# A change to a kernel

A Trainium2 kernel in raw Bass. Each change is traced through the code before it is run; then its result is given, and at the end why.

## The inputs

The reference program's inputs, by name, type and shape:

~~~text
x: float32 [6250, 256]
src: int32 [100000]
dst: int32 [100000]
L0_gnn_Wq: float32 [256, 256]
L0_gnn_bq: float32 [256]
L0_gnn_Wk: float32 [256, 256]
L0_gnn_bk: float32 [256]
L0_gnn_Wv: float32 [256, 256]
L0_gnn_bv: float32 [256]
L0_gnn_Wo: float32 [256, 256]
L0_gnn_bo: float32 [256]
L0_gnn_W1: float32 [256, 512]
L0_gnn_b1: float32 [512]
L0_gnn_W2: float32 [512, 256]
L0_gnn_b2: float32 [256]
L0_gnn_bn1_g: float32 [256]
L0_gnn_bn1_b: float32 [256]
L0_gnn_bn2_g: float32 [256]
L0_gnn_bn2_b: float32 [256]
L1_gnn_w1: float32 [256, 512]
L1_gnn_b1: float32 [512]
L1_gnn_eps1: float32 []
L1_gnn_w2: float32 [512, 512]
L1_gnn_b2: float32 [512]
L1_gnn_eps2: float32 []
L1_gnn_w3: float32 [512, 256]
L1_gnn_b3: float32 [256]
L1_gnn_eps3: float32 []
~~~

## The kernel

This version passes the check below. Parts that the changes do not touch are left out, as marked.

~~~python
import concourse.bass as bass
from concourse import mybir
from contextlib import ExitStack
import itertools
from collections import namedtuple
F32 = mybir.dt.float32
F32R = mybir.dt.float32r
BF16 = mybir.dt.bfloat16
I32 = mybir.dt.int32
ALU = mybir.AluOpType
ACT = mybir.ActivationFunctionType
AX = mybir.AxisListType
N = 6250
E = 100000
D = 256
# ... lines 16 to 19 left out
P = 128
NB = 125
BLOCKS = N // NB
PAIRS = BLOCKS // 2
# ... lines 24 to 26 left out
T = 17
# ... lines 28 to 42 left out
ROWS = CAP // ROW
FAR = 1.0e6
OV = 32
CHUNK = NB
CHUNKS_G = 5
# ... lines 48 to 53 left out
PIECE = 4
HIGH = -4096
WAIT_REGISTERS = itertools.count()
def wait_apart(engine, sem, value, least):
    if not isinstance(value, int):
        held = engine.alloc_register(f"wait_value{next(WAIT_REGISTERS)}")
        engine.reg_mov(held, value)
        value = engine.snap(held, min_val=1, max_val=1 << 20)
    engine.wait_ge(sem, least)
    engine.wait_ge(sem, value)
class InOrder:
    def __init__(self, engine, sem):
        self.engine, self.sem, self.n = engine, sem, 0
    def step(self, instruction):
        self.n += 1
        instruction.then_inc(self.sem, 1)
        self.engine.wait_ge(self.sem, self.n)
    def restart(self):
        if self.n:
            self.engine.sem_clear(self.sem)
        self.n = 0
def build(nc, x, src, dst, Wq, bq, Wk, bk, Wv, bv, Wo, bo, W1, b1, W2, b2, g1, be1, g2, be2,
# ... lines 76 to 82 stand in the diff
    pairs = nc.dram_tensor("pair_records", (E // ROW + ROWS, 2 * ROW), F32).ap()
    adjacency = nc.dram_tensor("adjacency", (DENSE, P, BLOCKS * NB), BF16).ap()
    spare = nc.dram_tensor("spare", (16, P), F32).ap()
    spare_rows = iter(range(16))
    with ExitStack() as ctx:
# ... lines 88 to 124 stand in the diff
        wo_sb = early_sb("wo_sb", [P, 2, D])
        wf1_sb = early_sb("wf1_sb", [P, 2, DFF])
        wf2_sb = early_sb("wf2_sb", [P, 4, D])
        def phase_semaphores(phase):
            taken = []
            def clear():
                nc.clear_and_free_semaphores(taken)
                nc.all_engine_barrier()
            def sem(name):
                taken.append(nc.alloc_semaphore(name))
                return taken[-1]
            phase.callback(clear)
            return sem
        def first_store(engine, stored):
            n = next(spare_rows)
            engine.dma_start(spare[n:n + 1, :], identity[0:1, :]).then_inc(stored, 16)
        def block_rows(table, b):
            return table[bass.ds(b * NB, NB), :]
        def node_columns(k, b):
            return hT[:, k, bass.ds(b * NB, NB)]
# ... lines 145 to 164 left out
            def piece(at, n):
                return arena[0:EP, at:at + n]
# ... lines 167 to 459 left out
            def pair(name):
                return [sem(f"{name}{s}") for s in range(2)]
            def tiles(name, shape):
                return [phase.enter_context(nc.sbuf_tensor(f"{name}{s}", shape, F32)) for s in range(2)]
            x_loaded, x_used = pair("x_loaded"), pair("x_used")
            var_ready, std_ready = sem("var_ready"), sem("std_ready")
# ... lines 466 to 468 left out
            x_sb, norm, row = tiles("x_sb", [NB, D]), tiles("norm", [NB, D]), tiles("row", [NB, TW])
            hTs, qk = tiles("hTs", [P, 2, NB]), tiles("qk", [NB, 2 * D])
            six, two = tiles("six", [NB, 6]), tiles("two", [NB, 2])
            std, head_sum = tiles("std", [NB, 1]), tiles("head_sum", [NB, HEADS])
# ... lines 473 to 475 left out
            def _(sp):
                with sp.Fori(0, PAIRS) as i:
                    for s in range(2):
                        sp.wait_ge(x_used[s], i + 1)
                        sp.dma_start(x_sb[s][:, :], block_rows(x, 2 * i + s)).then_inc(x_loaded[s], 16)
# ... lines 481 to 555 left out
        with ExitStack() as phase:
            sem = phase_semaphores(phase)
            def pair(name):
                return [sem(f"a_{name}{s}") for s in range(2)]
            def tiles(name, shape, dt=F32):
                return [phase.enter_context(nc.sbuf_tensor(f"a_{name}{s}", shape, dt)) for s in range(2)]
# ... lines 562 to 568 left out
            node_ready, spread_ready, shifted_ready, weights_ready = (pair("node_ready"), pair("spread_ready"), pair("shifted_ready"),
# ... lines 570 to 574 left out
# ... lines 575 to 580 stand in the diff
            biasT, scanned = tiles("biasT", [HEADS, P]), tiles("scanned", [HEADS, P + 1])
            ends, ends_parts = tiles("ends", [P, T, HEADS]), tiles("ends_parts", [P, 3, T, HEADS + 1], BF16)
# ... lines 583 to 594 left out
            CHUNKS = [(c, min(c + 4, T)) for c in range(0, T, 4)]
# ... lines 596 to 604 left out
            def counters(engine, name):
                regs = [engine.alloc_register(f"{name}{s}") for s in range(2)]
                for r in regs:
                    engine.reg_mov(r, 0)
                return regs
            def count_of(engine, reg):
                return engine.snap(reg, min_val=0, max_val=MOST)
# ... lines 612 to 1046 left out
        with ExitStack() as phase:
            sem = phase_semaphores(phase)
            def pair(name):
                return [sem(f"f_{name}{s}") for s in range(2)]
# ... lines 1051 to 1097 left out
                def rectify(s, i):
                    act.wait_ge(up_ready[s], i + 1)
                    for m in range(4):
                        act.activation(hidden[s][:, m, :], up_ps[s][m // 2][:, (m % 2) * NU:(m % 2 + 1) * NU], ACT.Relu,
                                       bias=b1T[:, m:m + 1]).then_inc(hidden_ready[s], 1)
# ... lines 1103 to 1107 left out
            def _(pe):
# ... lines 1109 to 1124 left out
                with pe.Fori(0, UNIT_PAIRS) as i:
                    up(1, i)
                    down(0, i)
# ... lines 1128 to 1250 stand in the diff
                def pair(name):
                    return [sem(f"l{n}_{name}{s}") for s in range(2)]
                def tiles(name, shape, dt=F32, count=2):
# ... lines 1254 to 1261 stand in the diff
                rows_loaded = [sem(f"l{n}_rows_loaded{r}") for r in range(2)]
                rows_cut, rows_higher, rows_lower = sem(f"l{n}_rows_cut"), sem(f"l{n}_rows_higher"), sem(f"l{n}_rows_lower")
                own_loaded, own_used = pair("own_loaded"), pair("own_used")
                onehot_ready, sums_ready, sums_read, z_ready = (pair("onehot_ready"), pair("sums_ready"), pair("sums_read"),
# ... lines 1266 to 1269 left out
                dve_order = sem(f"dve_order{6 + n}")
# ... lines 1271 to 1280 stand in the diff
                hiddenT = [piece(P, 2036 + s * 500, 4 * NB).rearrange("p (k n) -> p k n", n=NB) for s in range(2)]
                x1_sb = tiles("x1_sb", [NB, D]) if last_layer else None
# ... lines 1283 to 1301 stand in the diff
                            if 0 <= b - lag < BLOCKS:
                                stage(place(b - lag, j))
# ... lines 1304 to 1320 left out
                def counters(engine, name):
                    regs = [engine.alloc_register(f"{name}{n}_{t}") for t in range(2)]
# ... lines 1323 to 1328 stand in the diff
                    return engine.snap(reg, min_val=0, max_val=E)
                @block.sync
                def _(sp):
                    rounds, few = counters(sp, "sp_r"), counters(sp, "sp_f")
                    def load_weights():
# ... lines 1334 to 1344 left out
                    def load_records(k):
# ... lines 1346 to 1349 left out
                        with sp.Fori(lo, hi, RE) as at:
                            sp.wait_ge(round_gathered[k.t], count_of(sp, rounds[k.t]) + 1)
                            sp.dma_start(record[k.t][:, :, :].rearrange("p j c -> p (j c)"),
                                         edges[bass.ds(at, RE), :].rearrange("(p j) c -> p (j c)", j=T)).then_inc(record_loaded[k.t], 16)
                            sp.reg_add(rounds[k.t], rounds[k.t], 1)
                    def load_own(k):
                        sp.wait_ge(own_used[k.s], k.i + 1)
                        sp.dma_start(own[k.s][:, :], block_rows(table, k.b)).then_inc(own_loaded[k.s], 16)
                        if last_layer:
                            sp.wait_ge(x1_used[k.s], k.i + 1)
                            sp.dma_start(x1_sb[k.s][:, :], block_rows(x1, k.b)).then_inc(x1_loaded[k.s], 16)
                    def load_rows():
                        load_weights()
                        for m, (h0, h1) in enumerate(PIECES):
                            if m >= 2:
                                sp.wait_ge(rows_lower, m - 1)
# ... lines 1366 to 1375 stand in the diff
                            before = few_of(pool, few[k.t])
# ... lines 1377 to 1382 left out
                    def gather(k):
                        if k.dense:
                            gather_few(k)
# ... lines 1386 to 1410 stand in the diff
                            dve.wait_ge(rows_loaded[m % 2], (m // 2 + 1) * 32)
# ... lines 1412 to 1417 left out
                            dve.tensor_tensor(rows_sb[:, h0:h1, D:2 * D], taken[m % 2][:, 0:h1 - h0, :], cut[:, 0:h1 - h0, :],
                                              ALU.subtract).then_inc(rows_lower, 1)
# ... lines 1420 to 1423 left out
                    def onehot_few(k):
                        lo, hi = edge_range(dve, k)
                        with dve.Fori(lo, hi, OV) as at:
# ... lines 1427 to 1431 left out
                            dve.tensor_scalar(few_onehot[k.t][:, :], column[0:OV, 0:NB], few_relative[k.t][:, :], None,
                                              ALU.is_equal).then_inc(few_ready[k.t], 1)
                            dve.reg_add(few[k.t], few[k.t], 1)
                            order.restart()
                    def onehots(k):
# ... lines 1437 to 1440 left out
                        with dve.Fori(lo, hi, RE) as at:
                            before = count_of(dve, rounds[k.t])
# ... lines 1443 to 1466 stand in the diff
                            dve.wait_ge(stored[s], (k.i + 1) * 16)
                            order.step(dve.tensor_tensor(result[s][:, :], z[s][:, :], x1_sb[s][:, :], ALU.add))
                            dve.sem_inc(result_ready[s], 1)
                            dve.sem_inc(x1_used[s], 1)
# ... lines 1471 to 1477 stand in the diff
                        act.sem_inc(result_ready[s], 1)
# ... lines 1479 to 1481 left out
                    def mark_rows():
                        for m, (h0, h1) in enumerate(PIECES):
                            act.wait_ge(rows_cut, m + 1)
                            act.activation(rows_sb[:, h0:h1, 0:D], cut[:, 0:h1 - h0, :], ACT.Copy).then_inc(rows_higher, 1)
# ... lines 1486 to 1496 left out
                    def cast_first(k):
                        if k.dense:
                            for r in range(RING):
                                cast_part(k.u, r)
                            for r in range(RING):
                                load_part(k.u, RING + r)
# ... lines 1503 to 1513 left out
                    def rectify(k):
                        act.wait_ge(hidden_product[k.s], k.i + 1)
                        for m in range(4):
                            act.activation(hiddenT[k.s][:, m, :], hidden_ps[k.s][:, m * NB:(m + 1) * NB], ACT.Relu,
                                           bias=c1T[:, m:m + 1]).then_inc(hidden_ready[k.s], 1)
                    def store(k):
                        s = k.s
                        if not last_layer:
                            act.wait_ge(product[s], k.i + 1)
                            act.wait_ge(stored[s], (k.i + 1) * 16)
                            act.activation(result[s][:, :], product_ps[s][0:NB, 0:width], ACT.Copy).then_inc(result_ready[s], 1)
                        act.wait_ge(result_ready[s], k.i + 2)
# ... lines 1526 to 1532 stand in the diff
                        over_steps(act, [(cast_second, 0), (cast_first, -1), (store, 1)])
                    for s in range(2):
# ... lines 1535 to 1543 stand in the diff
# ... lines 1544 to 1546 left out
# ... lines 1547 to 1556 stand in the diff
# ... lines 1557 to 1563 left out
                            with pe.Fori(lo, hi, OV) as at:
# ... lines 1565 to 1567 left out
                                pe.matmul(total, few_onehot[k.t][:, :], few_rows[k.t][:, :], start=False, stop=False,
# ... lines 1569 to 1587 stand in the diff
# ... lines 1588 to 1609 left out
        def wide_layer(n, table, w):
            k_tiles = w // P
            with ExitStack() as phase:
                sem = phase_semaphores(phase)
                def pair(name):
                    return [sem(f"l{n}_{name}{s}") for s in range(2)]
                def tiles(name, shape):
                    return [phase.enter_context(nc.sbuf_tensor(f"l{n}_{name}{s}", shape, F32)) for s in range(2)]
                QUARTERS = [(0, 4), (4, 8), (8, 12), (12, T)]
                NQ = len(QUARTERS)
                record_loaded, round_gathered, quarters_used = pair("record_loaded"), pair("round_gathered"), pair("quarters_used")
                rows_gathered = [[sem(f"l{n}_rows_gathered{s}_{q}") for q in range(NQ)] for s in range(2)]
                onehot_ready, sums_ready, sums_read, z_ready = (pair("onehot_ready"), pair("sums_ready"), pair("sums_read"),
                                                                pair("z_ready"))
                own_loaded, own_used, sum_turned, zT_ready = pair("own_loaded"), pair("own_used"), pair("sum_turned"), pair("zT_ready")
                product, result_ready, stored = pair("product"), pair("result_ready"), pair("stored")
                dve_order = sem(f"dve_order{6 + n}")
                own, z = tiles("own", [NB, w]), tiles("z", [NB, w])
                zT = tiles("zT", [P, k_tiles, NB])
                result = tiles("result", [NB, D])
# ... lines 1630 to 1637 stand in the diff
                        for stage, lag in stages:
                            if 0 <= b - lag < BLOCKS:
                                stage((b - lag) % 2, j + (b - lag) // 2)
# ... lines 1641 to 1652 left out
                def counters(engine, name):
                    regs = [engine.alloc_register(f"{name}{n}_{s}") for s in range(2)]
                    for r in regs:
                        engine.reg_mov(r, 0)
                    return regs
                def count_of(engine, reg):
                    return engine.snap(reg, min_val=0, max_val=4 * BLOCKS)
# ... lines 1660 to 1751 left out
                def _(pe):
# ... lines 1753 to 1782 left out
                    def down(s, i):
# ... lines 1784 to 1787 left out
# ... lines 1788 to 1793 stand in the diff
        'L0_gnn_W1', 'L0_gnn_b1', 'L0_gnn_W2', 'L0_gnn_b2', 'L0_gnn_bn1_g', 'L0_gnn_bn1_b', 'L0_gnn_bn2_g', 'L0_gnn_bn2_b',
        'L1_gnn_w1', 'L1_gnn_b1', 'L1_gnn_eps1', 'L1_gnn_w2', 'L1_gnn_b2', 'L1_gnn_eps2', 'L1_gnn_w3', 'L1_gnn_b3', 'L1_gnn_eps3']
def kernel(**inputs):
# ... lines 1797 to 1801 left out
    for name in _INS:
# ... lines 1803 to 1806 left out
        args.append(nc.dram_tensor(f"in_{name}", a.shape, mybir.dt.from_np(a.dtype), kind="ExternalInput").ap())
# ... lines 1808 to 1811 left out
~~~

## The check

Each version is built for the chip and then run in the instruction-level simulator with its race detector on. The run must end, and the outputs must be finite and agree with the reference within bounds. A version can fail by a data race, a semaphore race, a deadlock, NaN or inf, wrong values, a read of memory that it has not written, or a refusal by the build. The simulator fills memory that was never written with NaN and refuses most reads of bytes that still belong to an earlier tile.

## Change 1, to the kernel above

~~~diff
--- before.py
+++ after.py
@@ -76,7 +76,7 @@
           w1, c1, eps1, w2, c2, eps2, w3, c3, eps3, out):
     edges = nc.dram_tensor("edge_records", (E + RE, REC), I32).ap()
     table0 = nc.dram_tensor("table0", (N, TW), F32).ap()
-    table1 = nc.dram_tensor("table1", (N, D), F32).ap()
+    table1 = nc.dram_tensor("table1", (N, 2 * D), F32R).ap()
     table2 = nc.dram_tensor("table2", (N, HID), F32).ap()
     table3 = nc.dram_tensor("table3", (N, D), F32).ap()
     x1 = nc.dram_tensor("x1", (N, D), F32).ap()
@@ -88,37 +88,37 @@
         def sb(name, shape, dt=F32):
             return ctx.enter_context(nc.sbuf_tensor(name, shape, dt))
         banks = [ctx.enter_context(nc.psum_tensor(f"bank{n}", [P, 512], F32)) for n in range(8)]
-        arena = sb("arena", [P, 2 * N])
+        columns = ctx.enter_context(ExitStack())
+        arena = columns.enter_context(nc.sbuf_tensor("arena", [P, 2 * N], F32, side="right"))
         hT = arena[:, :].rearrange("p (k n) -> p k n", k=2)
-        onehot = [sb(f"onehot{s}", [P, T, NB]) for s in range(2)]
         record = [sb(f"record{s}", [P, T, REC], I32) for s in range(2)]
         relative = [sb(f"relative{s}", [P, T]) for s in range(2)]
         identity = sb("identity", [P, P])
-        identity_bf = sb("identity_bf", [P, P], BF16)
         column = sb("column", [P, P])
         minus_base = sb("minus_base", [P, BLOCKS])
         zeros = sb("zeros", [P, 512], BF16)
-        end_mask = sb("end_mask", [P, T])
         eps_ln = sb("eps_ln", [P, 1])
         eps_bn = sb("eps_bn", [P, 1])
         first_edge = sb("first_edge", [1, BLOCKS + 1], I32)
         dense_ends = sb("dense_ends", [1, 2, BLOCKS], I32)
-        code_base = sb("code_base", [CHUNK, CHUNKS_G])
-        group_rows = sb("group_rows", [P, CHUNKS_G, ROWS], I32)
         moments = sb("moments", [P, 2, 2])
         gain = sb("gain", [P, 2])
         shift = sb("shift", [P, 2])
         spread = sb("spread", [P, 2])
-        boT = sb("boT", [P, 2])
-        b1T = sb("b1T", [P, 4])
         b2T = sb("b2T", [P, 2])
         bnT = sb("bnT", [P, 4, 2])
         c1T = sb("c1T", [P, 4])
         one_eps = sb("one_eps", [P, 3])
+        stats = sb("stats", [P, 2, BLOCKS, 6])
         early = ctx.enter_context(ExitStack())
         def early_sb(name, shape, dt=F32):
             return early.enter_context(nc.sbuf_tensor(name, shape, dt))
-        stats = early_sb("stats", [P, 2, BLOCKS, 6])
+        identity_bf = early_sb("identity_bf", [P, P], BF16)
+        end_mask = early_sb("end_mask", [P, T])
+        code_base = early_sb("code_base", [CHUNK, CHUNKS_G])
+        group_rows = early_sb("group_rows", [P, CHUNKS_G, ROWS], I32)
+        boT = early_sb("boT", [P, 2])
+        b1T = early_sb("b1T", [P, 4])
         scores = early_sb("scores", [NB, BLOCKS, HEADS])
         wqkv_sb = early_sb("wqkv_sb", [P, 2, 3 * D])
         bqkv_sb = early_sb("bqkv_sb", [NB, 3 * D])
@@ -575,6 +575,7 @@
             tables_ready = sem("tables_ready")
             dve_order = sem("dve_order3")
             gathered0 = [t[:, :] for t in tiles("gathered", [P, T * TW])]
+            onehot = tiles("onehot", [P, T, NB])
             onehot_bf, onehotT = tiles("onehot_bf", [P, T, P], BF16), tiles("onehotT", [NB, T, P], BF16)
             last_flag, reset, data = tiles("last_flag", [P, T]), tiles("reset", [P, HEADS, T]), tiles("data", [P, HEADS, T])
             local, bias = tiles("local", [P, HEADS, T]), tiles("bias", [P, HEADS])
@@ -1128,123 +1129,152 @@
                     up(0, i + 1)
                     down(1, i)
                 down(0, UNIT_PAIRS)
+        early.close()
+        first_rows = ctx.enter_context(ExitStack())
+        rows_first = first_rows.enter_context(nc.sbuf_tensor("rows_first", [NB, BLOCKS, 2 * D], F32R))
+        Place = namedtuple("Place", "b s i dense t u")
         with ExitStack() as phase:
             sem = phase_semaphores(phase)
             def pair(name):
                 return [sem(f"g_{name}{s}") for s in range(2)]
-            def tiles(name, shape):
-                return [phase.enter_context(nc.sbuf_tensor(f"g_{name}{s}", shape, F32)) for s in range(2)]
-            variance_ready, spread_ready = sem("g_variance"), sem("g_spread")
-            x_loaded, x_used, normed, turned = pair("x_loaded"), pair("x_used"), pair("normed"), pair("turned")
-            var_ready, std_ready = pair("var_ready"), pair("std_ready")
-            x1_ready, x1_stored, centred, h_ready, h_stored = (pair("x1_ready"), pair("x1_stored"), pair("centred"),
-                                                               pair("h_ready"), pair("h_stored"))
+            def tiles(name, shape, count=2):
+                return [phase.enter_context(nc.sbuf_tensor(f"g_{name}{s}", shape, F32)) for s in range(count)]
+            variance_ready, spread_ready, affine_ready = sem("g_variance"), sem("g_spread"), sem("g_affine")
+            x_loaded = [sem(f"g_x_loaded{u}") for u in range(4)]
+            normed, turned, stats_ready, std_ready = pair("normed"), pair("turned"), pair("stats_ready"), pair("std_ready")
+            x1_ready, centred = pair("x1_ready"), pair("centred")
+            x1_stored = [sem(f"g_x1_stored{u}") for u in range(4)]
+            h_ready, upper_cut, upper_ready, lower_ready = pair("h_ready"), pair("upper_cut"), pair("upper_ready"), pair("lower_ready")
+            rows_stored = sem("g_rows_stored")
             dve_order = sem("dve_order5")
-            x_sb, yT, x1_sb, norm, h_sb = (tiles("x_sb", [NB, D]), tiles("yT", [P, 2, NB]), tiles("x1_sb", [NB, D]),
-                                           tiles("norm", [NB, D]), tiles("h_sb", [NB, D]))
+            x_sb = tiles("x_sb", [NB, D], 4)
+            yT, x1_sb, norm, h_sb, upper = (tiles("yT", [P, 2, NB]), tiles("x1_sb", [NB, D], 4), tiles("norm", [NB, D]),
+                                            tiles("h_sb", [NB, D]), tiles("upper", [NB, D]))
             six, two, std = tiles("six", [NB, 6]), tiles("two", [NB, 2]), tiles("std", [NB, 1])
             y_ps = banks[0:2]
             block = phase.enter_context(nc.Block())
+            HEAD = 8
+            def place(b, j=0):
+                return Place(j * 4 + b, b % 2, j * 2 + b // 2, None, b % 4, j + b // 4)
+            def over_steps(engine, stages):
+                def step(b, j=0):
+                    for stage, lag in stages:
+                        if 0 <= b - lag < BLOCKS:
+                            stage(place(b - lag, j))
+                for b in range(HEAD):
+                    step(b)
+                with engine.Fori(0, (BLOCKS - HEAD) // 4) as j:
+                    for b in range(HEAD, HEAD + 4):
+                        step(b, j)
+                for b in range(BLOCKS - (BLOCKS - HEAD) % 4, BLOCKS + 7):
+                    step(b)
             @block.sync
             def _(sp):
-                with sp.Fori(0, PAIRS) as i:
-                    for s in range(2):
-                        sp.wait_ge(x_used[s], i + 1)
-                        sp.dma_start(x_sb[s][:, :], block_rows(x, 2 * i + s)).then_inc(x_loaded[s], 16)
+                def load_x(k):
+                    if not isinstance(k.b, int) or k.b >= 4:
+                        sp.wait_ge(turned[k.s], k.i)
+                    sp.dma_start(x_sb[k.t][:, :], block_rows(x, k.b)).then_inc(x_loaded[k.t], 16)
+                over_steps(sp, [(load_x, 0)])
+            @block.scalar
+            def _(act):
+                for s in range(2):
+                    act.sem_inc(x1_ready[s], 1)
+                    act.sem_inc(h_ready[s], 1)
+                    act.sem_inc(upper_ready[s], 1)
+                act.wait_ge(variance_ready, 1)
+                act.activation(spread[:, :], moments[:, :, 1], ACT.Sqrt, bias=eps_bn[:, :]).then_inc(spread_ready, 1)
+                act.wait_ge(affine_ready, 1)
+                def affine(k):
+                    act.wait_ge(turned[k.s], k.i + 1)
+                    for m in range(2):
+                        last = act.activation(yT[k.s][:, m, :], node_columns(m, k.b), ACT.Identity, bias=shift[:, m:m + 1],
+                                              scale=gain[:, m:m + 1])
+                    last.then_inc(normed[k.s], 1)
+                def keep_x1(k):
+                    act.wait_ge(turned[k.s], k.i + 2)
+                    act.wait_ge(x1_stored[k.t], (k.u + 1) * 16)
+                    if not isinstance(k.b, int) or k.b >= 4:
+                        act.wait_ge(centred[k.s], k.i)
+                    act.activation(x1_sb[k.t][:, :], y_ps[k.s][0:NB, 0:D], ACT.Copy).then_inc(x1_ready[k.s], 1)
+                def deviation(k):
+                    act.wait_ge(stats_ready[k.s], k.i + 1)
+                    act.wait_ge(centred[k.s], k.i + 1)
+                    act.activation(std[k.s][:, :], two[k.s][:, 1:2], ACT.Sqrt, bias=eps_ln[0:NB, :]).then_inc(std_ready[k.s], 1)
+                def rectify(k):
+                    act.wait_ge(centred[k.s], k.i + 2)
+                    act.wait_ge(lower_ready[k.s], k.i + 1)
+                    act.activation(h_sb[k.s][:, :], norm[k.s][:, :], ACT.Relu).then_inc(h_ready[k.s], 1)
+                def keep_upper(k):
+                    act.wait_ge(upper_cut[k.s], k.i + 1)
+                    act.activation(rows_first[:, bass.ds(k.b, 1), 0:D].rearrange("p o c -> p (o c)"), upper[k.s][:, :],
+                                   ACT.Copy).then_inc(upper_ready[k.s], 1)
+                over_steps(act, [(affine, 0), (keep_x1, 1), (deviation, 2), (rectify, 4), (keep_upper, 6)])
+            @block.tensor
+            def _(pe):
+                for s in range(2):
+                    pe.sem_inc(turned[s], 1)
+                def turn_and_add(k):
+                    pe.wait_ge(normed[k.s], k.i + 1)
+                    pe.wait_ge(x_loaded[k.t], k.u * 16 + 16)
+                    pe.wait_ge(x1_ready[k.s], k.i + 1)
+                    for m in range(2):
+                        pe.matmul(y_ps[k.s][0:NB, m * P:(m + 1) * P], yT[k.s][:, m, :], identity[:, :], start=True, stop=False)
+                        last = pe.matmul(y_ps[k.s][0:NB, m * P:(m + 1) * P], identity[0:NB, 0:NB], x_sb[k.t][:, m * P:(m + 1) * P],
+                                         start=False, stop=True)
+                    last.then_inc(turned[k.s], 1)
+                over_steps(pe, [(turn_and_add, 0)])
             @block.vector
             def _(dve):
                 order = InOrder(dve, dve_order)
                 norm_affine(dve, order, 1, UNITS, variance_ready, spread_ready)
+                dve.sem_inc(affine_ready, 1)
+                for s in range(2):
+                    dve.sem_inc(centred[s], 1)
+                    dve.sem_inc(lower_ready[s], 1)
                 order.restart()
-                for s in range(2):
-                    dve.sem_inc(x_used[s], 1)
-                    dve.sem_inc(std_ready[s], 1)
-                def affine(s, i):
-                    for m in range(2):
-                        order.step(dve.tensor_scalar(yT[s][:, m, :], node_columns(m, 2 * i + s), gain[:, m:m + 1], shift[:, m:m + 1],
-                                                     ALU.mult, ALU.add))
-                    dve.sem_inc(normed[s], 1)
+                def spread_of(k):
+                    dve.wait_ge(x1_ready[k.s], k.i + 2)
+                    order.step(dve.bn_stats(six[k.s][:, :], x1_sb[k.t][:, :]))
+                    order.step(dve.bn_aggr(two[k.s][:, :], six[k.s][:, :]))
+                    dve.sem_inc(stats_ready[k.s], 1)
+                def centre(k):
+                    dve.wait_ge(std_ready[k.s], k.i + 1)
+                    dve.wait_ge(h_ready[k.s], k.i + 1)
+                    order.step(dve.reciprocal(std[k.s][:, :], std[k.s][:, :]))
+                    order.step(dve.tensor_scalar(norm[k.s][:, :], x1_sb[k.t][:, :], two[k.s][:, 0:1], std[k.s][:, 0:1],
+                                                 ALU.subtract, ALU.mult))
+                    dve.sem_inc(centred[k.s], 1)
+                def split(k):
+                    dve.wait_ge(h_ready[k.s], k.i + 2)
+                    dve.wait_ge(upper_ready[k.s], k.i + 1)
+                    order.step(dve.tensor_scalar(upper[k.s][:, :].bitcast(I32), h_sb[k.s][:, :].bitcast(I32), HIGH, None,
+                                                 ALU.bitwise_and))
+                    dve.sem_inc(upper_cut[k.s], 1)
+                    dve.tensor_tensor(rows_first[:, bass.ds(k.b, 1), D:2 * D].rearrange("p o c -> p (o c)"), h_sb[k.s][:, :],
+                                      upper[k.s][:, :], ALU.subtract).then_inc(lower_ready[k.s], 1)
                     order.restart()
-                def residual(s, i):
-                    dve.wait_ge(turned[s], i + 1)
-                    dve.wait_ge(x_loaded[s], (i + 1) * 16)
-                    dve.wait_ge(x1_stored[s], (i + 1) * 16)
-                    order.step(dve.tensor_tensor(x1_sb[s][:, :], y_ps[s][0:NB, 0:D], x_sb[s][:, :], ALU.add))
-                    dve.sem_inc(x1_ready[s], 1)
-                    dve.sem_inc(x_used[s], 1)
-                    order.step(dve.bn_stats(six[s][:, :], x1_sb[s][:, :]))
-                    order.step(dve.bn_aggr(two[s][:, :], six[s][:, :]))
-                    dve.sem_inc(var_ready[s], 1)
-                    order.restart()
-                def centre(s, i):
-                    dve.wait_ge(std_ready[s], i + 2)
-                    dve.wait_ge(h_ready[s], i + 1)
-                    order.step(dve.reciprocal(std[s][:, :], std[s][:, :]))
-                    order.step(dve.tensor_scalar(norm[s][:, :], x1_sb[s][:, :], two[s][:, 0:1], std[s][:, 0:1],
-                                                 ALU.subtract, ALU.mult))
-                    dve.sem_inc(centred[s], 1)
-                    order.restart()
-                affine(0, 0)
-                affine(1, 0)
-                residual(0, 0)
-                with dve.Fori(0, PAIRS - 1) as i:
-                    residual(1, i)
-                    affine(0, i + 1)
-                    centre(0, i)
-                    affine(1, i + 1)
-                    residual(0, i + 1)
-                    centre(1, i)
-                residual(1, PAIRS - 1)
-                centre(0, PAIRS - 1)
-                centre(1, PAIRS - 1)
-            @block.scalar
-            def _(act):
-                for s in range(2):
-                    act.sem_inc(h_ready[s], 1)
-                act.wait_ge(variance_ready, 1)
-                act.activation(spread[:, :], moments[:, :, 1], ACT.Sqrt, bias=eps_bn[:, :]).then_inc(spread_ready, 1)
-                def deviation(s, i):
-                    act.wait_ge(var_ready[s], i + 1)
-                    act.activation(std[s][:, :], two[s][:, 1:2], ACT.Sqrt, bias=eps_ln[0:NB, :]).then_inc(std_ready[s], 1)
-                def rectify(s, i):
-                    act.wait_ge(centred[s], i + 1)
-                    act.wait_ge(h_stored[s], (i + 1) * 16)
-                    act.activation(h_sb[s][:, :], norm[s][:, :], ACT.Relu).then_inc(h_ready[s], 1)
-                deviation(0, 0)
-                with act.Fori(0, PAIRS - 1) as i:
-                    deviation(1, i)
-                    rectify(0, i)
-                    deviation(0, i + 1)
-                    rectify(1, i)
-                deviation(1, PAIRS - 1)
-                rectify(0, PAIRS - 1)
-                rectify(1, PAIRS - 1)
+                over_steps(dve, [(spread_of, 2), (centre, 3), (split, 5)])
             @block.gpsimd
             def _(pool):
-                for s in range(2):
-                    first_store(pool, x1_stored[s])
-                    first_store(pool, h_stored[s])
-                with pool.Fori(0, PAIRS) as i:
-                    for s in range(2):
-                        wait_apart(pool, x1_ready[s], i + 1, 1)
-                        pool.dma_start(block_rows(x1, 2 * i + s), x1_sb[s][:, :]).then_inc(x1_stored[s], 16)
-                        wait_apart(pool, h_ready[s], i + 2, 1)
-                        pool.dma_start(block_rows(table1, 2 * i + s), h_sb[s][:, :]).then_inc(h_stored[s], 16)
-                for s in range(2):
-                    pool.wait_ge(x1_stored[s], 16 * (PAIRS + 1))
-                    pool.wait_ge(h_stored[s], 16 * (PAIRS + 1))
-            @block.tensor
-            def _(pe):
-                with pe.Fori(0, PAIRS) as i:
-                    for s in range(2):
-                        pe.wait_ge(normed[s], i + 1)
-                        for m in range(2):
-                            last = pe.transpose(y_ps[s][0:NB, m * P:(m + 1) * P], yT[s][:, m, :], identity[:, :])
-                        last.then_inc(turned[s], 1)
-        early.close()
-        Place = namedtuple("Place", "b s i dense t u")
+                for u in range(4):
+                    first_store(pool, x1_stored[u])
+                def store_x1(k):
+                    wait_apart(pool, x1_ready[k.s], k.i + 2, 2)
+                    pool.dma_start(block_rows(x1, k.b), x1_sb[k.t][:, :]).then_inc(x1_stored[k.t], 16)
+                def store_rows(k):
+                    wait_apart(pool, upper_ready[k.s], k.i + 2, 2)
+                    wait_apart(pool, lower_ready[k.s], k.i + 2, 2)
+                    pool.dma_start(block_rows(table1, k.b), rows_first[:, bass.ds(k.b, 1), :].rearrange("p o c -> p (o c)")).then_inc(rows_stored, 16)
+                over_steps(pool, [(store_x1, 1), (store_rows, 6)])
+                for u in range(4):
+                    pool.wait_ge(x1_stored[u], 16 * (1 + (BLOCKS - u + 3) // 4))
+                pool.wait_ge(rows_stored, 16 * BLOCKS)
+        columns.close()
         def mixed_layer(n, table):
             last_layer = n == 2
+            halves = not last_layer
+            row_width = 2 * D if halves else D
+            kind = F32R if halves else F32
             k_tiles = D // P
             with ExitStack() as phase:
                 sem = phase_semaphores(phase)
@@ -1254,8 +1284,10 @@
                     return [phase.enter_context(nc.sbuf_tensor(f"l{n}_{name}{s}", shape, dt)) for s in range(count)]
                 QUARTERS = [(0, 4), (4, 8), (8, 12), (12, T)]
                 NQ = len(QUARTERS)
-                record_loaded, round_gathered, quarters_used = pair("record_loaded"), pair("round_gathered"), pair("quarters_used")
-                rows_gathered = [[sem(f"l{n}_rows_gathered{t}_{q}") for q in range(NQ)] for t in range(2)]
+                record_loaded, round_gathered = pair("record_loaded"), pair("round_gathered")
+                GATHERS = 1 if halves else 2
+                quarters_used = [sem(f"l{n}_quarters_used{g}") for g in range(GATHERS)]
+                rows_gathered = [[sem(f"l{n}_rows_gathered{g}_{q}") for q in range(NQ)] for g in range(GATHERS)]
                 part_loaded = [sem(f"l{n}_part_loaded{r}") for r in range(RING)]
                 part_cast = [sem(f"l{n}_part_cast{r}") for r in range(RING)]
                 part_used = [sem(f"l{n}_part_used{r}") for r in range(RING)]
@@ -1271,10 +1303,11 @@
                 few_loaded, few_gathered, few_ready, few_used = (pair("few_loaded"), pair("few_gathered"), pair("few_ready"),
                                                                  pair("few_used"))
                 few_record, few_relative = tiles("few_record", [OV, REC], I32), tiles("few_relative", [OV, 1])
-                few_onehot, few_rows = tiles("few_onehot", [OV, NB]), tiles("few_rows", [OV, D])
+                few_onehot, few_rows = tiles("few_onehot", [OV, NB], kind), tiles("few_rows", [OV, row_width], kind)
                 width = HID if n == 0 else D
+                work = phase.enter_context(nc.sbuf_tensor(f"l{n}_work", [P, 3036 + 2 * D], F32))
                 def piece(rows, at, n):
-                    return arena[0:rows, 2 * T * D + at:2 * T * D + at + n]
+                    return work[0:rows, at:at + n]
                 z = [piece(NB, s * D, D) for s in range(2)]
                 result = [piece(NB, 2 * D + s * HID, width) for s in range(2)]
                 zT = [piece(P, 1536 + s * 250, 2 * NB).rearrange("p (k n) -> p k n", n=NB) for s in range(2)]
@@ -1283,19 +1316,21 @@
                 weights_loaded = sem(f"l{n}_weights_loaded")
                 w1_sb, w2_sb = ((tiles("w1_sb", [P, 2, HID], F32, 1)[0], tiles("w2_sb", [P, 4, HID], F32, 1)[0]) if n == 0 else (None, None))
                 c3_sb = tiles("c3_sb", [NB, D], F32, 1)[0] if last_layer else None
-                own = tiles("own", [NB, D])
+                own = None if halves else tiles("own", [NB, D])
+                lower = [piece(NB, 3036 + s * D, D) for s in range(2)]
                 packed = tiles("packed", [P, PART, NB], BF16, RING)
                 part = tiles("part", [P, PART, NB], F32R, RING)
-                rows_sb = phase.enter_context(nc.sbuf_tensor(f"l{n}_rows", [NB, BLOCKS, 2 * D], F32R))
+                rows_sb = rows_first if halves else phase.enter_context(nc.sbuf_tensor(f"l{n}_rows", [NB, BLOCKS, 2 * D], F32R))
                 PIECES = [(h, min(h + PIECE, BLOCKS)) for h in range(0, BLOCKS, PIECE)]
-                taken = [arena[0:NB, 2 * T * D + r * PIECE * D:2 * T * D + (r + 1) * PIECE * D].rearrange("p (h c) -> p h c", c=D) for r in range(2)]
-                cut = arena[0:NB, 2 * T * D + 2 * PIECE * D:2 * T * D + 3 * PIECE * D].rearrange("p (h c) -> p h c", c=D)
-                gathered = [arena[:, t * T * D:(t + 1) * T * D].rearrange("p (j c) -> p j c", c=D) for t in range(2)]
+                taken = [piece(NB, r * PIECE * D, PIECE * D).rearrange("p (h c) -> p h c", c=D) for r in range(2)]
+                cut = piece(NB, 2 * PIECE * D, PIECE * D).rearrange("p (h c) -> p h c", c=D)
+                gathered = tiles("gathered", [P, T, row_width], kind, GATHERS)
+                onehot = tiles("onehot", [P, T, NB], kind)
                 sum_ps, turn_ps, product_ps, hidden_ps = banks[0:2], banks[2:4], banks[4:6], banks[6:8]
                 target = table2 if n == 0 else out
                 def place(b, j):
-                    u = b // 2
-                    return Place(j * 4 + b, b % 2, j * 2 + u, b % 2 == 1, u % 2, j * 2 + u)
+                    u, odd = b // 2, 1 - b % 2 if halves else b % 2
+                    return Place(j * 4 + 2 * u + odd, b % 2, j * 2 + u, odd == 1, u % 2, j * 2 + u)
                 def over_steps(engine, stages, after_first=None):
                     def step(b, j=0):
                         for stage, lag in stages:
@@ -1323,6 +1358,8 @@
                     for r in regs:
                         engine.reg_mov(r, 0)
                     return regs
+                def buffer_of(k):
+                    return 0 if halves else k.t
                 def count_of(engine, reg):
                     return engine.snap(reg, min_val=0, max_val=4 * BLOCKS)
                 def few_of(engine, reg):
@@ -1366,10 +1403,13 @@
                             for p0, p1 in ((0, 112), (112, NB)):
                                 sp.dma_start(taken[m % 2][p0:p1, 0:h1 - h0, :],
                                              table[h0 * NB:h1 * NB, :].rearrange("(h p) c -> p h c", p=NB)[p0:p1, :, :]).then_inc(rows_loaded[m % 2], 16)
-                    over_steps(sp, [(load_records, 0), (load_own, 1)], load_rows)
+                    if halves:
+                        over_steps(sp, [(load_records, 0)], load_weights)
+                    else:
+                        over_steps(sp, [(load_records, 0), (load_own, 1)], load_rows)
                 @block.gpsimd
                 def _(pool):
-                    rounds, few = counters(pool, "pool_r"), counters(pool, "pool_f")
+                    rounds, few, filled = counters(pool, "pool_r"), counters(pool, "pool_f"), counters(pool, "pool_g")
                     def gather_few(k):
                         lo, hi = edge_range(pool, k)
                         with pool.Fori(lo, hi, OV) as at:
@@ -1386,25 +1426,28 @@
                             return
                         lo, hi = edge_range(pool, k)
                         with pool.Fori(lo, hi, RE) as at:
-                            before = count_of(pool, rounds[k.t])
-                            wait_apart(pool, record_loaded[k.t], before * 16 + 16, 16)
+                            g = buffer_of(k)
+                            wait_apart(pool, record_loaded[k.t], count_of(pool, rounds[k.t]) * 16 + 16, 16)
+                            before = count_of(pool, filled[g])
                             for q, (j0, j1) in enumerate(QUARTERS):
-                                wait_apart(pool, quarters_used[k.t], before * NQ + q + 1, 1)
+                                wait_apart(pool, quarters_used[g], before * NQ + q + 1, 1)
                                 for j in range(j0, j1):
                                     pool.indirect_dma_start(
-                                        out=gathered[k.t][:, j, :], out_offset=None, in_=table,
+                                        out=gathered[g][:, j, :], out_offset=None, in_=table,
                                         in_offset=bass.IndirectOffsetOnAxis(ap=record[k.t][:, j, 0:1], axis=0),
-                                    ).then_inc(rows_gathered[k.t][q], 16)
+                                    ).then_inc(rows_gathered[g][q], 16)
                             pool.reg_add(rounds[k.t], rounds[k.t], 1)
+                            pool.reg_add(filled[g], filled[g], 1)
                     over_steps(pool, [(gather, 0)])
                 @block.vector
                 def _(dve):
                     order = InOrder(dve, dve_order)
-                    rounds, few = counters(dve, "dve_r"), counters(dve, "dve_f")
+                    rounds, few, used, seen = (counters(dve, "dve_r"), counters(dve, "dve_f"), counters(dve, "dve_g"),
+                                               counters(dve, "dve_s"))
                     for s in range(2):
                         dve.sem_inc(sums_read[s], 1)
-                        dve.sem_inc(own_used[s], 1)
                         if last_layer:
+                            dve.sem_inc(own_used[s], 1)
                             dve.sem_inc(x1_used[s], 1)
                     def split_rows():
                         for m, (h0, h1) in enumerate(PIECES):
@@ -1443,24 +1486,37 @@
                             dve.wait_ge(record_loaded[k.t], before * 16 + 16)
                             order.step(dve.tensor_scalar(relative[k.t][:, :], record[k.t][:, :, 1].bitcast(F32),
                                                          minus_base[:, bass.ds(k.b, 1)], None, ALU.add))
-                            dve.wait_ge(quarters_used[k.t], before * NQ + NQ)
+                            g = buffer_of(k)
+                            dve.wait_ge(quarters_used[g], count_of(dve, seen[k.t]) * NQ + NQ)
                             for j in range(T):
-                                last = dve.tensor_scalar(onehot[k.t][:, j, :], column[:, 0:NB], relative[k.t][:, j:j + 1], None, ALU.is_equal)
+                                last = dve.tensor_scalar(onehot[k.t][:, j, :], column[:, 0:NB], relative[k.t][:, j:j + 1], None,
+                                                         ALU.is_equal)
                             last.then_inc(onehot_ready[k.t], 1)
                             dve.reg_add(rounds[k.t], rounds[k.t], 1)
+                            dve.reg_add(used[g], used[g], 1)
+                            dve.reg_mov(seen[k.t], count_of(dve, used[g]))
                             order.restart()
                     def finish(k):
                         s = k.s
                         dve.wait_ge(sums_ready[s], k.i + 1)
                         if not last_layer:
                             dve.wait_ge(sum_turned[s], k.i + 1)
-                        dve.wait_ge(own_loaded[s], (k.i + 1) * 16)
-                        order.step(dve.scalar_tensor_tensor(z[s][:, :], own[s][:, :], one_eps[0:NB, n:n + 1],
-                                                            sum_ps[s][0:NB, 0:D], ALU.mult, ALU.add))
-                        dve.sem_inc(own_used[s], 1)
-                        if k.dense:
-                            order.step(dve.tensor_tensor(z[s][:, :], z[s][:, :], sum_ps[s][0:NB, D:2 * D], ALU.add))
-                        dve.sem_inc(sums_read[s], 1)
+                        if halves:
+                            mine = rows_sb[:, bass.ds(k.b, 1), :].rearrange("p o c -> p (o c)").bitcast(F32)
+                            dve.scalar_tensor_tensor(z[s][:, :], mine[:, 0:D], one_eps[0:NB, n:n + 1], sum_ps[s][0:NB, 0:D],
+                                                     ALU.mult, ALU.add)
+                            order.step(dve.scalar_tensor_tensor(lower[s][:, :], mine[:, D:2 * D], one_eps[0:NB, n:n + 1],
+                                                                sum_ps[s][0:NB, D:2 * D], ALU.mult, ALU.add))
+                            dve.sem_inc(sums_read[s], 1)
+                            order.step(dve.tensor_tensor(z[s][:, :], z[s][:, :], lower[s][:, :], ALU.add))
+                        else:
+                            dve.wait_ge(own_loaded[s], (k.i + 1) * 16)
+                            order.step(dve.scalar_tensor_tensor(z[s][:, :], own[s][:, :], one_eps[0:NB, n:n + 1],
+                                                                sum_ps[s][0:NB, 0:D], ALU.mult, ALU.add))
+                            dve.sem_inc(own_used[s], 1)
+                            if k.dense:
+                                order.step(dve.tensor_tensor(z[s][:, :], z[s][:, :], sum_ps[s][0:NB, D:2 * D], ALU.add))
+                            dve.sem_inc(sums_read[s], 1)
                         if last_layer:
                             order.step(dve.tensor_tensor(z[s][:, :], z[s][:, :], c3_sb[:, :], ALU.add))
                             dve.wait_ge(x1_loaded[s], (k.i + 1) * 16)
@@ -1471,7 +1527,7 @@
                         else:
                             dve.sem_inc(z_ready[s], 1)
                         order.restart()
-                    over_steps(dve, [(onehots, 0), (finish, 1)], split_rows)
+                    over_steps(dve, [(onehots, 0), (finish, 1)], None if halves else split_rows)
                 @block.scalar
                 def _(act):
                     for s in range(2):
@@ -1526,7 +1582,10 @@
                         act.dma_start(block_rows(target, k.b), result[s][:, :]).then_inc(stored[s], 16)
                     for r in range(RING):
                         load_part(0, r)
-                    mark_rows()
+                    if halves:
+                        cast_first(place(0, 0))
+                    else:
+                        mark_rows()
                     if n == 0:
                         over_steps(act, [(cast_second, 0), (cast_first, -1), (copy_turned, 1), (rectify, 2), (store, 3)])
                     else:
@@ -1535,9 +1594,10 @@
                         act.wait_ge(stored[s], 16 * (PAIRS + 1))
                 @block.tensor
                 def _(pe):
-                    rounds, few = counters(pe, "pe_r"), counters(pe, "pe_f")
+                    rounds, few, emptied = counters(pe, "pe_r"), counters(pe, "pe_f"), counters(pe, "pe_g")
+                    for g in range(GATHERS):
+                        pe.sem_inc(quarters_used[g], NQ)
                     for s in range(2):
-                        pe.sem_inc(quarters_used[s], NQ)
                         pe.sem_inc(round_gathered[s], 1)
                         pe.sem_inc(few_used[s], 1)
                         if not last_layer:
@@ -1547,10 +1607,11 @@
                     def inputs_here():
                         if not last_layer:
                             pe.wait_ge(weights_loaded, 32)
+                            return
                         pe.wait_ge(rows_higher, len(PIECES))
                         pe.wait_ge(rows_lower, len(PIECES))
                     def sums(k):
-                        total = sum_ps[k.s][0:NB, 0:D]
+                        total = sum_ps[k.s][0:NB, 0:row_width]
                         lo, hi = edge_range(pe, k)
                         pe.wait_ge(sums_read[k.s], k.i + 1)
                         if k.dense:
@@ -1569,19 +1630,21 @@
                                           skip_group_check=True).then_inc(few_used[k.t], 1)
                                 pe.reg_add(few[k.t], few[k.t], 1)
                         else:
-                            pe.matmul(total, zeros[:, 0:NB], zeros[:, 0:D], start=True, stop=True)
+                            pe.matmul(total, zeros[:, 0:NB], zeros[:, 0:row_width], start=True, stop=True)
                             with pe.Fori(lo, hi, RE) as at:
-                                before = count_of(pe, rounds[k.t])
-                                pe.wait_ge(onehot_ready[k.t], before + 1)
+                                g = buffer_of(k)
+                                pe.wait_ge(onehot_ready[k.t], count_of(pe, rounds[k.t]) + 1)
+                                before = count_of(pe, emptied[g])
                                 for q, (j0, j1) in enumerate(QUARTERS):
-                                    pe.wait_ge(rows_gathered[k.t][q], (before + 1) * (16 * (j1 - j0)))
+                                    pe.wait_ge(rows_gathered[g][q], (before + 1) * (16 * (j1 - j0)))
                                     for j in range(j0, j1):
-                                        last = pe.matmul(total, onehot[k.t][:, j, :], gathered[k.t][:, j, :], start=False,
+                                        last = pe.matmul(total, onehot[k.t][:, j, :], gathered[g][:, j, :], start=False,
                                                          stop=(j == T - 1), skip_group_check=True)
                                         if j == T - 2:
                                             last.then_inc(round_gathered[k.t], 1)
-                                    last.then_inc(quarters_used[k.t], 1)
+                                    last.then_inc(quarters_used[g], 1)
                                 pe.reg_add(rounds[k.t], rounds[k.t], 1)
+                                pe.reg_add(emptied[g], emptied[g], 1)
                         pe.matmul(sum_ps[k.s][0:NB, 0:2], zeros[:, 0:NB], zeros[:, 0:2], start=False, stop=True,
                                   skip_group_check=True).then_inc(sums_ready[k.s], 1)
                     def turn(k):
@@ -1630,8 +1693,8 @@
                 weights_loaded = sem(f"l{n}_weights_loaded")
                 w3_sb = phase.enter_context(nc.sbuf_tensor(f"l{n}_w3_sb", [P, 4, D], F32))
                 c2_sb = phase.enter_context(nc.sbuf_tensor(f"l{n}_c2_sb", [NB, HID], F32))
-                wide = phase.enter_context(nc.sbuf_tensor(f"l{n}_wide", [P, T * w], F32))
-                gathered = [arena[:, 0:T * w], wide[:, :]]
+                onehot = tiles("onehot", [P, T, NB])
+                gathered = [t[:, :] for t in tiles("gathered", [P, T * w])]
                 sum_ps, turn_ps, product_ps = banks[0:2], banks[2:4], banks[4:6]
                 def over_steps(engine, stages):
                     def step(b, j=0):
@@ -1788,6 +1851,7 @@
                         last.then_inc(product[s], 1)
                     over_steps(pe, [(rounds_of, 0), (turn, 1), (down, 2)])
         mixed_layer(0, table1)
+        first_rows.close()
         wide_layer(1, table2, HID)
         mixed_layer(2, table3)
 _INS = ['x', 'src', 'dst', 'L0_gnn_Wq', 'L0_gnn_bq', 'L0_gnn_Wk', 'L0_gnn_bk', 'L0_gnn_Wv', 'L0_gnn_bv', 'L0_gnn_Wo', 'L0_gnn_bo',
~~~

### Trace

**Step 1. The diff in order.**
- `table1` becomes (N, 512) F32R.
- `arena` moves to the right side under `columns`. Global `onehot` goes. `identity_bf`, `end_mask`, `code_base`, `group_rows`, `boT`, `b1T` become early, and `stats` becomes persistent.
- The attention phase gets its own `onehot`.
- `early.close()` moves before the g phase, and `rows_first` [125, 50, 512] F32R is allocated.
- The g phase is rewritten: affine on ACT, residual by PE accumulation into banks 0 and 1, four x and x1 buffers, and the upper/lower split written into `rows_first`.
- `mixed_layer` gets `halves`: 512-wide gathers with one buffer, dense block first, own rows taken from `rows_sb`, counters `filled`/`used`/`seen`/`emptied`, and a `work` tensor in place of arena pieces.
- `wide_layer` gets its own `onehot` and `gathered`. `first_rows.close()` follows layer 0.

**Step 2. Does anything freed early get read later?** The g phase reads `identity`, `eps_ln`, `eps_bn`, `gain`, `shift` and `moments`, all still `sb`. `norm_affine` may read `stats`, which is now `sb` too. Every phase ends in `nc.all_engine_barrier()`, registered first and so run last, so `rows_first` over early bytes is ordered. `arena` lives until `columns.close()`, after the last `node_columns`. Uses of `onehot` or `identity_bf` in left-out lines cannot be checked.

**Step 3. g loop coverage.** `(50-8)//4` = 10 trips cover b = 8 to 47. The tail runs 48 to 56. At lag 6 the last block is 49, at b = 55. In the loop `load_x` has b ≥ 8 and `keep_x1` b ≥ 7, so the non-int test agrees with "b ≥ 4".

**Step 4. x buffers.** Block 4 has s=0, i=2, t=0 and waits `turned[0]` ≥ 2. The initial 1 plus block 0 makes 2, and block 0 was the last reader of `x_sb[0]`. Middle block 24 has i=12 and waits 12; block 20 (i=10) leaves 12. `x_loaded` waits `u*16+16`, and the next load on it comes only after its reader has finished. No partial count can meet that wait.

**Step 5. PE and banks.** `turn_and_add` waits `x1_ready` ≥ i+1, which `keep_x1` of block i-1 gives; block 0 uses the initial increment. `keep_x1` waits `turned` ≥ i+2. PE and ACT therefore alternate on each bank. The m=1 `start=True` clears the bank's bits, but the m=0 pair is already complete, and the PSUM page of the Trainium skill says only bits are cleared, not data. The shapes are [128,125]ᵀ·[128,128] and [125,125]ᵀ·[125,128], with matching outputs.

**Step 6. Is `x1_sb` or `std` overwritten early?** For b=4, `keep_x1` waits `x1_stored[0]` ≥ 32 (first store and block 0) and `centred[0]` ≥ 2 (initial and block 0). Both the reader and the DMA are done. `deviation` waits `centred` ≥ i+1, which means the previous user of `std[s]` is done. `two[s]` is rewritten by `spread_of(b+2)` at DVE step b+4, after `centre(b)`, which waited for `std_ready`. That closes the ACT read of it.

**Step 7. norm, h_sb, upper.** `centre` waits `h_ready` ≥ i+1, `rectify` waits `lower_ready` ≥ i+1, and `split` waits `upper_ready` ≥ i+1. Each starts at 1 and each names block i-1. `split` steps its mask before the subtraction reads `upper`. `store_rows` waits both writers at i+2.

**Step 8. Can the g engines block each other?** ACT step b needs `centre(b-4)` and `split(b-6)`, both in DVE step b-1. These need `deviation(b-4)`, `rectify(b-6)` and `keep_upper(b-8)`, all in ACT step b-2. `deviation(b-2)` needs `spread_of(b-2)`, first in DVE step b, whose input is `keep_x1(b-2)` of ACT step b-1. `keep_x1(b-1)` needs the store of b-5, pool step b-4, behind `store_rows(b-11)`. There is no cycle. `order.restart()` follows every split, so the DVE loop enters and leaves with n=0.

**Step 9. Final g counts.** `1+(50-u+3)//4` gives 14, 14, 13, 13: thirteen, thirteen, twelve and twelve blocks plus the first store. `rows_stored` waits 800 for 50 DMAs. `first_store` is called four times, as before, so the 16 spare rows do not run out here.

**Step 10. Dense first in layer 0.** b=0 gives block 1, dense, u=0; b=1 gives block 0. Since `cast_first` has lag -1, place 0 would be skipped, but `cast_first(place(0, 0))` runs it beforehand. ACT step 0 then does `cast_second(0)`, and step 1 does `cast_first(2)` after PE's `sums(0)`. `rows_first` is full before the phase, so `inputs_here` returning early loses no needed wait.

**Step 11. Single gather buffer.** The initial `quarters_used[0]` is 4. Round 0 waits 1 to 4. Round 1 quarter 0 waits 5, met when PE finishes quarter 0 of round 0. `filled` and `emptied` walk the same sparse order although t alternates. `rows_gathered[0][3]` expects 80 per round from five DMAs. The next round's DMAs on that semaphore start only after PE has waited, so no mixture can satisfy it.

**Step 12. Is `onehot[t]` still protected?** `seen[t]` holds the total rounds after the last use of t. After rounds 0 (t=0) and 1 (t=1), `seen` is 1 and 2. Round 2 on t=0 waits 1·4+4 = 8, so round 0 is consumed. In layer 2, g=t and `seen` equals the old count. Layer 0 has 25 sparse blocks; 100000 edges in rounds of 2176 give at most about 71, under the snap bound of 200.

**Step 13. Sums and `finish`.** `total` is 512 fp32, exactly one bank, and `zeros` has 512 columns. Gathered rows, one-hots and few rows are all F32R in layer 0. Each `scalar_tensor_tensor` has one PSUM input. The first one has no step, but the second, later on the same queue, is waited on before z is read, and the VectorE page says one intervening DVE op removes the stale read. `own_used` and `own_loaded` lose both their incrementers and their waiters in layer 0.

**Step 14. F32R DMA.** The DMA page says a float32r destination always casts and that casting needs GpSimd. The `table1` store is on `pool` and the gathers are `pool.indirect_dma_start`. The gather into `few_rows` is in left-out lines.

**Step 15. Work tensor and space.** Pieces end at 3036+512 = 3548, the allocation. `taken` and `cut` end at 3072 and serve only layer 2, where `lower` is unused. Layer 0's large tensors go from about 186.8 KB to 185.8 KB, with `stats` adding 2400 bytes, so growth is small. PART and RING are not printed, so the total cannot be formed. In the g phase, `rows_first` 102400, arena 50000 and about 16 KB of tiles fit.

**Step 16. Weighing.** No printed wait is short and no cycle appears. The remaining doubt is in the build: the `rearrange` over a sliced unit axis, `side="right"`, and names in left-out lines. The riskiest new access is `onehot[k.t]` being rewritten under a shared `quarters_used[0]`, closed by `dve.reg_mov(seen[k.t], count_of(dve, used[g]))`. The forecast is a pass.

Verdict before the run: it passes the check (chance of passing: 75 in 100).

### Result

The version passed the check. It also gave the right result on a Trainium2 chip.

## Why change 1 passed

A near version deadlocked:

~~~text
DeadlockException: Deadlock detected!
simulate(): machine quiescent with 7 timeline(s) still parked — deadlock:
  The program has branches, so an instruction said to be still to come may never run.
  Core 0: DVE is stuck at I-14802 (TensorScalarPtr, kernel.py:1458): l0_rows_loaded0 (Sem118) is 0 and must be >= 32. Nothing found on this core adds to it under that name.
  Core 0: ACT is stuck at I-15896 (Activation, kernel.py:1568): l0_sum_turned0 (Sem139) is 1 and must be >= 2. PE I-16535 (Matmult, kernel.py:1653) would add 1, but comes 23 instructions after I-24437, where PE is stuck; 6 more instructions would add to it.
[cut]
~~~

From that version to this one:

~~~diff
--- before.py
+++ after.py
@@ -1528,5 +1528,5 @@
                             dve.sem_inc(z_ready[s], 1)
                         order.restart()
-                    over_steps(dve, [(onehots, 0), (finish, 1)], split_rows)
+                    over_steps(dve, [(onehots, 0), (finish, 1)], None if halves else split_rows)
                 @block.scalar
                 def _(act):
~~~

The place most easily broken is layer 0's set-up. There `rows_sb` is `rows_first`, already split by the g phase, so every stage that built the rows in `mixed_layer` must go on all engines together. SP drops the loads: under `halves` it calls `over_steps(sp, [(load_records, 0)], load_weights)` instead of passing `load_rows`. ACT runs `cast_first(place(0, 0))` instead of `mark_rows()`, and PE's `inputs_here` returns before its `rows_higher` and `rows_lower` waits. DVE keeps step with `over_steps(dve, [(onehots, 0), (finish, 1)], None if halves else split_rows)`.

The near version differs in that line alone and passes `split_rows` always. Its `dve.wait_ge(rows_loaded[m % 2], (m // 2 + 1) * 32)` asks for 32 at m = 0. The printed increments of `rows_loaded` are in `load_rows`, which layer 0 never calls. The message says just that: `l0_rows_loaded0` is 0, must be >= 32, and nothing found adds to it. ACT's stop on `l0_sum_turned0` is likely a consequence; the message places PE's increment behind PE's own stop, and PE's wait is cut off.

The rule comes from the code and the message: a wait must be removed with its last incrementer. Layer 2 still passes both `load_rows` and `split_rows`, as the earlier kernel did in both layers.

The trace in hindsight. No step decides this risk. Step 10 comes nearest: it sees that `rows_first` is full before the phase and that `inputs_here` may return early. It does not follow `rows_loaded` from SP to DVE, and neither step 1 nor any later step mentions the `split_rows` edit. Step 13 makes the matching check, but for `own_used` and `own_loaded`.

Recounted and right: tail 48 to 56, final counts 14, 14, 13, 13, the wait of 8 in round 2, and `work` ending at 3548.

Steps 2, 14 and 15 left points to unprinted lines. The pass settles the build doubts of step 16 (`rearrange`, `side="right"`), the space left open in step 15 and, for this input, the use of freed names.

To carry over. When a change skips the loads of a buffer for one case, list each semaphore those loads raise and check that every engine's wait on it is skipped under the same condition, helper stages passed as arguments included.
